# A change to a kernel

A Trainium2 kernel in raw Bass. Each change is traced through the code before it is run; then its result is given, and at the end why.

## The inputs

From the reference program:

~~~python
kernel_name = 'mk_lm_tower_d1_tok_ids1024_r4_1a863f'
~~~

The reference program's inputs, by name, type and shape:

~~~text
x: int32 [4, 512]
L0_tok_v: float32 [512, 1]
L0_tok_Wk: float32 [256, 256]
L0_tok_Wq: float32 [256, 256]
L0_tok_Wv: float32 [256, 256]
L0_attn_qkv_w: float32 [768, 256]
L0_attn_qkv_b: float32 [768]
L0_attn_out_w: float32 [256, 256]
L0_attn_out_b: float32 [256]
L0_ffn_W1: float32 [1024, 256]
L0_ffn_b1: float32 [1024]
L0_ffn_W2: float32 [256, 1024]
L0_ffn_b2: float32 [256]
L0_ffn_scale: float32 []
~~~

## The kernel

This version passes the check below. Parts that the changes do not touch are left out, as marked.

~~~python
from contextlib import ExitStack
from itertools import islice
import numpy as np
import concourse.bass as bass
from concourse import mybir
F32 = mybir.dt.float32
F32R = mybir.dt.float32r
I32 = mybir.dt.int32
ALU = mybir.AluOpType
ACT = mybir.ActivationFunctionType
AX = mybir.AxisListType
P = 128
B, T = 4, 512
D = 256
HID = 1024
HEADS, HD = 16, 16
NT = T // P
ND = D // P
NH = HID // P
GH = 4
NG = HEADS // GH
GR = GH * HD
VW = 32
MAXROW = 96
STK = MAXROW + 2
SLOTS = 3
LEAD = 24
EARLY = 3
WIDE = 44
GELUS = 4
EPS = 1e-5
PROBS = 3
RING = 2
def tower_kernel(nc, A):
    ctx = ExitStack()
    with ctx:
        def sb(name, shape, dt=F32):
            return ctx.enter_context(nc.sbuf_tensor(name, shape, dt))
        def sem(name):
            return ctx.enter_context(nc.semaphore(name))
        one_r = sb("one_r", [P, P], F32R)
        ident = one_r[:, :].bitcast(F32)
        causal = sb("causal", [P, P])
        iota_free = sb("iota_free", [P, D])
        row_id = sb("row_id", [P, ND])
        minus_half = sb("minus_half", [P, NT])
        toep = [sb(f"toep_{c}", [P, T], F32R) for c in "hl"]
        g_mat = [sb(f"g_mat_{c}", [P, ND, D], F32R) for c in "hl"]
        wvT = [sb(f"wvT_{c}", [P, ND, D], F32R) for c in "hl"]
        wqkvT = [sb(f"wqkvT_{c}", [P, ND, 3 * D], F32R) for c in "hl"]
        woT = [sb(f"woT_{c}", [P, ND, D], F32R) for c in "hl"]
        qk_bias = sb("qk_bias", [P, 4])
        v_bias = sb("v_bias", [P, D])
        out_bias = sb("out_bias", [P, D])
        b1_col = sb("b1_col", [P, NH])
        b2_row = sb("b2_row", [P, D])
        scale = sb("scale", [P, 1])
        idx_row = sb("idx_row", [P, T], I32)
        idx_col_i = sb("idx_col_i", [P, (B + 1) * NT], I32)
# ... lines 60 to 64 left out
        tok_n = sb("tok_n", [P, NT, D])
        qk = [sb(f"qk_{c}", [P, 4, T], F32R) for c in "hl"]
        h = sb("h", [P, NT, D])
        xn = sb("xn", [P, NT, D])
        xT = [sb(f"xT_{c}", [P, ND, T], F32R) for c in "hl"]
        stats = sb("stats", [P, NT, 6])
        mean_var = sb("mean_var", [P, NT, 2])
        var_eps = sb("var_eps", [P, NT])
        rstd = sb("rstd", [P, NT])
        shift = sb("shift", [P, NT])
        table_switch = sb("table_switch", [P, 1])
        k_stack = sb("k_stack", [P, SLOTS, GH * T], F32R)
        q_stack = sb("q_stack", [P, SLOTS, GH * T], F32R)
        v_ext = sb("v_ext", [P, NT, HEADS, VW])
        probs = sb("probs", [P, PROBS * GH * T])
        row_max = sb("row_max", [P, 2, GH * NT])
        neg_max = [sb(f"neg_max_{c}", [GH * NT, 2, P], F32R) for c in "hl"]
        attT = sb("attT", [P, T])
        inv_sum = sb("inv_sum", [P, NT, GH])
        odd_scaled = sb("odd_scaled", [P, ND, 8])
        hidT = [sb(f"hidT_{c}", [P, RING, T], F32R) for c in "hl"]
        def cut(pool, at, *shape):
            n = int(np.prod(shape))
            names = " ".join(f"d{i}" for i in range(len(shape)))
            sizes = {f"d{i}": s for i, s in enumerate(shape[1:], 1)}
            v = pool[:, at:at + n]
            return v if len(shape) == 1 else v.rearrange(f"p ({names}) -> p {names}", **sizes)
        mixT = xT
# ... lines 93 to 97 left out
        w2_now = [cut(pool_a, 4096, NH, D), cut(pool_a, 6144, NH, D)]
        probs_ring = probs[:, :].rearrange("p (s h n) -> p s h n", s=PROBS, h=GH)
        w1_full = probs[:, 2048:4096].rearrange("p (j n) -> p j n", j=ND)
        w2_full = probs[:, 4096:6144].rearrange("p (k n) -> p k n", k=NH)
        gelu = probs[:, 0:2048].rearrange("p (k n) -> p k n", k=GELUS)
        ident_made = attT[:, 0:P]
        rows = [hidT[c][:, 0, 0:D] for c in range(2)]
        wstage = probs[:, :]
        def pb(name, shape):
            return ctx.enter_context(nc.psum_tensor(name, shape, F32))
        bank = [pb(f"bank{n}", [P, T])[:, :] for n in range(8)]
        QG, EV, MIX = (0, 1, 2, 3), (0, 1, 2, 3), (0, 1)
        ATT_FIRST, TOK_FIRST = (2, 3, 0, 1), (2, 3, 0, 1)
        ATT, TOK = (4, 4, 4, 4), (7, 5, 6, 4)
        TOK_ORDER = (2, 3, 0, 1)
        TURN, QK, V = ((2, 3), (4, 5), (2, 3)), (4, 5, 2, 3), (2, 3)
        ODD, SUM, UP = 4, (0, 1, 6, 7), (2, 3, 4, 5)
        def max_bank(n):
            return (4 if n < LEAD else 3) + n % 3
        def scoresT_bank(n):
            return n % 3 if n < WIDE else (2, 0, 1, 3, 5)[(n - WIDE) % 5]
        idx_in = sem("idx_in")
        cols_in = sem("cols_in")
        small_loaded = sem("small_loaded")
        w_loaded = [sem(f"w_loaded{i}") for i in range(4)]
        consts = sem("consts")
        split_h, split_l = sem("split_h"), sem("split_l")
        g_made, g_split_h = sem("g_made"), sem("g_split_h")
        v_set, stacks_set = sem("v_set"), sem("stacks_set")
        idx_ready = sem("idx_ready")
        S = {n: sem(n) for n in (
            "onehot_made", "qg_sum", "mix_sum", "ev_sum", "qg_made", "mix_h", "mix_l", "ev_made",
            "att_sum", "att_masked", "att_h", "att_l", "tok_sum", "tok_made",
            "tok_eps", "tok_rstd", "tok_normed", "h_eps", "h_rstd", "h_normed", "h_shift", "rest_normed", "turned", "xT_h", "xT_l", "rows_h", "rows_l", "odd_turned", "odd_made",
            "qk_sum", "qk_h", "qk_l", "v_sum", "v_made",
            "scores", "reduced", "max_turned", "max_h", "max_l",
            "scoresT", "exped", "pv_done", "attT_made", "att_turned", "recip", "att_out",
            "bias_added", "proj_sum", "resid", "b2_added", "bcast",
            "w1_made", "w1_h", "w1_l", "w2_made", "w2_h", "w2_l",
            "hid_sum", "gelu_made", "hid_h", "hid_l", "hid_used", "out_made")}
        stack_in = [sem(f"stack_in{g}") for g in range(NG)]
        max_in = [sem(f"max_in{g}") for g in range(NG)]
        w1_in, w2_in = sem("w1_in"), sem("w2_in")
        h_free = sem("h_free")
        def seq_waits(eng, b, ahead=0):
            def wait(name, k):
                eng.wait_ge(S[name], b * COUNT[name] + (ahead * COUNT[name] + k))
            return wait
        COUNT = dict(
            onehot_made=6, qg_sum=4, mix_sum=2, ev_sum=4, qg_made=4, mix_h=2, mix_l=2, ev_made=4,
            att_sum=4, att_masked=4, att_h=4, att_l=4, tok_sum=4, tok_made=4,
            tok_eps=1, tok_rstd=1, tok_normed=4, h_eps=2, h_rstd=2, h_normed=1, h_shift=1, rest_normed=3, turned=6, xT_h=6, xT_l=6, rows_h=1, rows_l=1, odd_turned=1, odd_made=1,
            qk_sum=4, qk_h=4, qk_l=4, v_sum=2, v_made=4,
            scores=64, reduced=64, max_turned=4, max_h=4, max_l=4,
            scoresT=64, exped=64, pv_done=16, attT_made=4, att_turned=4, recip=4, att_out=4,
            bias_added=4, proj_sum=4, resid=4, b2_added=4, bcast=4,
            w1_made=4, w1_h=4, w1_l=4, w2_made=2, w2_h=2, w2_l=2,
            hid_sum=8, gelu_made=8, hid_h=8, hid_l=8, hid_used=8, out_made=4)
        def f32(ap):
            return ap.bitcast(F32)
        SPLITS = [(toep, 0, T, 0), (wvT, T, ND * D, 0), (wqkvT, 1024, ND * 3 * D, 1), (woT, 2560, ND * D, 1)]
        def flat(t):
            v = t[:]
            return v if len(v.shape) == 2 else v.rearrange("p a b -> p (a b)")
        block = ctx.enter_context(nc.Block())
        @block.sync
        def _(sp):
# ... lines 165 to 181 left out
            sp.dma_start(b2_row[:, :], A["b2"].partition_broadcast(P)).then_inc(small_loaded, 16)
            sp.dma_start(scale[:, :], A["scale"].partition_broadcast(P)).then_inc(small_loaded, 16)
            sp.sem_inc(h_free, 1)
            sp.wait_ge(S["onehot_made"], ND)
            sp.dma_start(idx_row[:, :], A["idx"][1].partition_broadcast(P)).then_inc(idx_in, 16)
            sp.wait_ge(stacks_set, 2)
            def k_rows(g):
                for slot, part in enumerate((0, 1, 0)):
                    sp.dma_start(f32(k_stack[HD * slot:HD * (slot + 1), g % SLOTS, :]),
                                 f32(qk[part][GR * (g % 2):GR * (g % 2 + 1), 2 + g // 2, :])).then_inc(stack_in[g], 16)
            def q_rows(g):
                for slot, part in enumerate((0, 0, 1)):
                    sp.dma_start(f32(q_stack[HD * slot:HD * (slot + 1), g % SLOTS, :]),
                                 f32(qk[part][GR * (g % 2):GR * (g % 2 + 1), g // 2, :])).then_inc(stack_in[g], 16)
            def first_stacks(wait):
                wait("qk_h", 1)
                wait("qk_l", 1)
                k_rows(0)
                wait("qk_h", 2)
                wait("qk_l", 2)
                q_rows(0)
                k_rows(1)
                q_rows(1)
            first_stacks(seq_waits(sp, 0))
            def sequence(b, more):
                wait = seq_waits(sp, b)
                def stack_max(g):
                    wait("max_h", g + 1)
                    wait("max_l", g + 1)
                    for part in range(2):
                        sp.dma_start(f32(q_stack[MAXROW + part:MAXROW + part + 1, g % SLOTS, :]),
                                     f32(neg_max[part][:, g % 2, :])).then_inc(max_in[g], 16)
                if more:
                    seq_waits(sp, b, 1)("onehot_made", ND)
                    sp.dma_start(idx_row[:, :], A["idx"][b + 2].partition_broadcast(P)).then_inc(idx_in, 16)
                wait("qk_h", 4)
                wait("qk_l", 4)
                k_rows(2)
                q_rows(2)
                stack_max(0)
                stack_max(1)
                wait("scoresT", GH * NT)
                k_rows(3)
                q_rows(3)
                stack_max(2)
                stack_max(3)
                wait("pv_done", NG * NT - PROBS + 1)
                sp.dma_start(w1_full, A["w1T"]).then_inc(w1_in, 16)
                wait("pv_done", NG * NT - PROBS + 2)
                sp.dma_start(w2_full, A["w2T"]).then_inc(w2_in, 16)
                if more:
                    first_stacks(seq_waits(sp, b, 1))
                for i in range(NT):
                    wait("out_made", i + 1)
                    sp.dma_start(A["out"][b, P * i:P * (i + 1), :], h[:, i, :]).then_inc(h_free, 16)
            with sp.Fori(0, B - 1) as b:
                sequence(b, True)
            sequence(B - 1, False)
            sp.wait_ge(h_free, 64 * B + 1)
        @block.gpsimd
        def _(pool):
# ... lines 243 to 266 left out
            def inverse_std(wait, norm, part, first, last):
                wait(f"{norm}_eps", part + 1)
                pool.tensor_tensor(rstd[:, first:last], var_eps[:, first:last], minus_half[:, first:last], ALU.pow)\
                    .then_inc(S[f"{norm}_rstd"], 1)
            inverse_std(seq_waits(pool, 0), "tok", 0, 0, NT)
            def sequence(b, more):
                wait = seq_waits(pool, b)
                pool.wait_ge(h_free, b * 64 + 1)
                for i in range(NT):
                    wait("tok_made", i + 1)
                    pool.tensor_tensor(h[:, i, :], tok[:, i, :], out_bias[:, :], ALU.add)\
                        .then_inc(S["bias_added"], 1)
                inverse_std(wait, "h", 0, 0, 1)
                inverse_std(wait, "h", 1, 1, NT)
                for i in range(4):
                    wait("w1_h", i + 1)
                    cols = slice(D * i, D * (i + 1))
                    pool.tensor_tensor(w1_now[1][:, :, cols], w1_full[:, :, cols], f32(w1_now[0][:, :, cols]),
                                       ALU.subtract).then_inc(S["w1_l"], 1)
                if more:
                    inverse_std(seq_waits(pool, b, 1), "tok", 0, 0, NT)
                wait("h_normed", 1)
                wait("rest_normed", NT - 1)
                for i in range(NT):
                    pool.tensor_tensor(h[:, i, :], h[:, i, :], b2_row[:, :], ALU.add)\
                        .then_inc(S["b2_added"], 1)
# ... lines 293 to 296 left out
        def _(act):
            for j in range(ND):
                act.wait_ge(g_made, j + 1)
                act.activation(g_mat[0][:, j, :], bank[j][:, 0:D], ACT.Copy).then_inc(g_split_h, 1)
            def tok_operands(wait):
                for j in range(ND):
                    for part in range(2):
                        wait("qg_sum", 2 * j + part + 1)
                        act.activation(qgT[part][:, j, :], bank[QG[2 * j + part]], ACT.Copy).then_inc(S["qg_made"], 1)
                for i in range(NT):
                    wait("ev_sum", i + 1)
                    act.activation(ev[:, i, :, :], bank[EV[i]], ACT.Copy).then_inc(S["ev_made"], 1)
            def mix_high(wait, j):
                wait("mix_sum", j + 1)
                act.activation(mixT[0][:, j, :], bank[MIX[j]], ACT.Copy).then_inc(S["mix_h"], 1)
            def tok_out(wait, n, i, banks):
                wait("tok_sum", n + 1)
                act.activation(tok[:, i, :], bank[banks[i]][:, 0:D], ACT.Copy, bias=0.001)\
                    .then_inc(S["tok_made"], 1)
            def turned_high(wait, n, j):
                wait("turned", ND * n + j + 1)
                act.activation(xT[0][:, j, :], bank[TURN[n][j]], ACT.Copy).then_inc(S["xT_h"], 1)
            def qk_high(wait, n):
                f = (2, 0, 3, 1)[n]
                wait("qk_sum", n + 1)
                act.activation(qk[0][:, f, :], bank[QK[n]], ACT.Identity, bias=qk_bias[:, f:f + 1])\
                    .then_inc(S["qk_h"], 1)
            first = seq_waits(act, 0)
            tok_operands(first)
            for j in range(ND):
# ... lines 327 to 329 left out
            for j in range(ND):
                turned_high(first, 0, j)
            act.wait_ge(small_loaded, 16 * 6)
            for n in range(4):
                qk_high(first, n)
            def sequence(b, more):
                wait, wait_next = seq_waits(act, b), seq_waits(act, b, 1)
                def max_high(g):
                    wait("max_turned", g + 1)
                    act.activation(neg_max[0][:, g % 2, :], bank[7][0:GH * NT, 0:P], ACT.Copy, scale=-1.0)\
                        .then_inc(S["max_h"], 1)
                if more:
                    tok_operands(wait_next)
                max_high(0)
                if more:
                    for j in range(ND):
                        mix_high(wait_next, j)
                for s in range(NG * NT):
                    g, kb = s // NT, s % NT
                    for i in range(GH):
                        n = GH * s + i
                        wait("scoresT", n + 1)
                        if s >= PROBS and i == 0:
                            wait("pv_done", s - PROBS + 1)
                        act.activation(probs_ring[:, s % PROBS, i, :], bank[scoresT_bank(n)], ACT.Exp,
                                       scale=float(HD) ** -0.5).then_inc(S["exped"], 1)
                        if i == 1 and kb == 2 and g + 1 < NG:
                            max_high(g + 1)
                        if i == 1 and kb == 1 and g >= 1:
                            wait("pv_done", NT * g)
                            act.activation(attT[:, :], bank[6], ACT.Copy).then_inc(S["attT_made"], 1)
                turned_high(wait, 1, 0)
                wait("pv_done", NT * NG)
                act.activation(attT[:, :], bank[6], ACT.Copy).then_inc(S["attT_made"], 1)
                act.activation(table_switch[:, 0:1], minus_half[:, 0:1], ACT.Gelu)
                turned_high(wait, 1, 1)
                if more:
                    wait("bias_added", NT)
                    for n, i in enumerate(TOK_ORDER):
                        tok_out(wait_next, n, i, TOK)
                wait("h_normed", 1)
                act.activation(rows[0], xn[:, 0, :], ACT.Copy).then_inc(S["rows_h"], 1)
                wait("h_rstd", 2)
                wait("h_shift", 1)
                for i in range(1, NT):
                    act.activation(xn[:, i, :], h[:, i, :], ACT.Identity, scale=rstd[:, i:i + 1],
                                   bias=shift[:, i:i + 1]).then_inc(S["rest_normed"], 1)
                for j in range(ND):
                    turned_high(wait, 2, j)
                def w1_high(i):
                    wait("w1_made", i + 1)
                    cols = slice(D * i, D * (i + 1))
                    act.activation(w1_now[0][:, :, cols], w1_full[:, :, cols], ACT.Copy).then_inc(S["w1_h"], 1)
                w1_high(0)
                w1_high(1)
                def w2_high(j):
                    wait("w2_made", j + 1)
                    act.activation(w2_now[0][:, j::ND, :], w2_full[:, j::ND, :], ACT.Copy).then_inc(S["w2_h"], 1)
                def hidden_high(k):
                    if k >= RING:
                        wait("hid_used", k - RING + 1)
                    act.wait_ge(S["gelu_made"], b * NH + k + 1)
                    act.activation(hidT[0][:, k % RING, :], gelu[:, k % GELUS, :], ACT.Copy).then_inc(S["hid_h"], 1)
                for k in range(NH):
                    wait("hid_sum", k + 1)
# ... lines 395 to 416 left out
        def _(dve):
            def one_hot(step, seq):
                if step < ND:
                    dve.tensor_scalar(onehotT[:, step, :], idx_row[:, :],
                                      row_id[:, step:step + 1], None, ALU.is_equal).then_inc(S["onehot_made"], 1)
                else:
                    i = step - ND
                    dve.tensor_scalar(onehot[:, i, :], iota_free[:, :], idx_col[:, bass.ds(seq * NT + i, 1)], None,
                                      ALU.is_equal).then_inc(S["onehot_made"], 1)
# ... lines 426 to 432 left out
            def weight_low(n):
                dst, at, width, _ = SPLITS[n]
                dve.wait_ge(split_h, n + 1)
                dve.tensor_tensor(flat(dst[1]), wstage[:, at:at + width], f32(flat(dst[0])), ALU.subtract)\
                    .then_inc(split_l, 1)
# ... lines 438 to 443 left out
            def mix_low(wait, j):
                wait("mix_h", j + 1)
                dve.tensor_tensor(mixT[1][:, j, :], bank[MIX[j]], f32(mixT[0][:, j, :]), ALU.subtract)\
                    .then_inc(S["mix_l"], 1)
            def att_split(wait, k, banks):
                wait("att_sum", k + 1)
                diag = bank[banks[k]][:, P * k:P * (k + 1)]
                dve.tensor_tensor(diag, diag, causal[:, :], ALU.mult).then_inc(S["att_masked"], 1)
                cols = slice(tri[k], tri[k] + T - P * k)
                wait("att_masked", k + 1)
                dve.tensor_copy(att[0][:, cols], bank[banks[k]][:, P * k:T]).then_inc(S["att_h"], 1)
                wait("att_h", k + 1)
                dve.tensor_tensor(att[1][:, cols], bank[banks[k]][:, P * k:T], f32(att[0][:, cols]),
                                  ALU.subtract).then_inc(S["att_l"], 1)
            def row_stats(wait, src, made, i):
                wait(made, i + 1)
                dve.bn_stats(stats[:, i, :], src[:, i, :])
            def variance(norm, first, last):
                dve.drain()
                for i in range(first, last):
                    dve.bn_aggr(mean_var[:, i, :], stats[:, i, :])
                dve.drain()
                dve.tensor_scalar(var_eps[:, first:last], mean_var[:, first:last, 1], EPS, None, ALU.add)\
                    .then_inc(S[f"{norm}_eps"], 1)
            def apply_norm(wait, dst, src, norm, part, first, last):
                wait(f"{norm}_rstd", part + 1)
                for i in range(first, last):
                    dve.tensor_scalar(dst[:, i, :], src[:, i, :], mean_var[:, i, 0:1], rstd[:, i:i + 1],
                                      ALU.subtract, ALU.mult).then_inc(S[f"{norm}_normed"], 1)
            def turned_low(wait, n, j):
                wait("xT_h", ND * n + j + 1)
                dve.tensor_tensor(xT[1][:, j, :], bank[TURN[n][j]], f32(xT[0][:, j, :]),
                                  ALU.subtract).then_inc(S["xT_l"], 1)
            def qk_low(wait, n):
                f = (2, 0, 3, 1)[n]
                wait("qk_h", n + 1)
                dve.scalar_tensor_tensor(out=qk[1][:, f, :], in0=bank[QK[n]],
                                         scalar=qk_bias[:, f:f + 1], in1=f32(qk[0][:, f, :]),
                                         op0=ALU.add, op1=ALU.subtract).then_inc(S["qk_l"], 1)
            def values(wait, i):
                wait("v_sum", i // 2 + 1)
                dve.tensor_tensor(
                    v_ext[:, i, :, 0:HD],
                    bank[V[i // 2]][:, D * (i % 2):D * (i % 2 + 1)].rearrange("p (h d) -> p h d", d=HD),
                    v_bias[:, :].rearrange("p (h d) -> p h d", d=HD), ALU.add).then_inc(S["v_made"], 1)
            def max_of(wait, n):
                g = n // (GH * NT)
                at = n % (GH * NT)
                wait("scores", n + 1)
                dve.reduce_max(row_max[:, g % 2, at:at + 1], bank[max_bank(n)], axis=AX.X)\
                    .then_inc(S["reduced"], 1)
            first = seq_waits(dve, 0)
            for j in range(ND):
                mix_low(first, j)
            for k in range(NT):
                att_split(first, k, ATT_FIRST)
            for i in range(NT):
# ... lines 501 to 510 left out
            for i in range(NT):
                values(first, i)
            for n in range(EARLY):
                if n < 2:
                    qk_low(first, 2 + n)
                max_of(first, n)
            weight_low(3)
            dve.wait_ge(idx_in, 32)
            for step in range(6):
                one_hot(step, 1)
            def sequence(b, more):
                wait, wait_next = seq_waits(dve, b), seq_waits(dve, b, 1)
                def max_low(g):
                    wait("max_h", g + 1)
                    dve.scalar_tensor_tensor(out=neg_max[1][:, g % 2, :], in0=bank[7][0:GH * NT, 0:P], scalar=-1.0,
                                             in1=f32(neg_max[0][:, g % 2, :]), op0=ALU.mult, op1=ALU.subtract)\
                        .then_inc(S["max_l"], 1)
                def normalise(g):
                    wait("att_turned", g + 1)
                    o = bank[7].rearrange("p (n h w) -> p n h w", n=NT, h=GH)
                    dve.reciprocal(inv_sum[:, :, :], o[:, :, :, HD]).then_inc(S["recip"], 1)
                    wait("recip", g + 1)
                    dve.tensor_tensor(
                        xn[:, :, GR * g:GR * (g + 1)].rearrange("p n (h d) -> p n h d", h=GH), o[:, :, :, 0:HD],
                        inv_sum[:, :, :].unsqueeze(3).broadcast_to([P, NT, GH, HD]), ALU.mult)\
                        .then_inc(S["att_out"], 1)
                MG = GH * NT
                for n in range(EARLY, MG + 5):
                    max_of(wait, n)
                    if n == MG + 1:
                        max_low(0)
                    if more and n >= MG + 3:
                        mix_low(wait_next, n - MG - 3)
                for n in range(MG + 5, NG * MG):
                    max_of(wait, n)
                    if n % MG == 2 and n > 2 * MG:
                        max_low(n // MG - 1)
                    if n == 3 * MG - 1:
                        normalise(0)
                normalise(1)
                max_low(NG - 1)
                if more:
                    for k in range(NT):
                        att_split(wait_next, k, ATT)
                normalise(2)
                turned_low(wait, 1, 0)
# ... lines 557 to 568 left out
                apply_norm(wait, xn, h, "h", 0, 0, 1)
                wait("rows_h", 1)
                dve.tensor_tensor(rows[1], xn[:, 0, :], f32(rows[0]), ALU.subtract).then_inc(S["rows_l"], 1)
                wait("odd_turned", 1)
                dve.tensor_scalar(odd_scaled[:, :, :], bank[ODD].rearrange("p (j n) -> p j n", n=P)[:, 0:ND, 2:18:2],
                                  scale[:, 0:1], None, ALU.mult).then_inc(S["odd_made"], 1)
                wait("h_rstd", 2)
                dve.scalar_tensor_tensor(out=shift[:, 1:NT], in0=mean_var[:, 1:NT, 0], scalar=-1.0, in1=rstd[:, 1:NT],
                                         op0=ALU.mult, op1=ALU.mult).then_inc(S["h_shift"], 1)
                wait("odd_made", 1)
                dve.wait_ge(w1_in, b * 16 + 16)
                def w1_fold(i):
                    wait("bcast", i // 2 + 1)
                    for j in range(ND):
                        last = dve.scalar_tensor_tensor(
                            out=w1_full[:, j, D * i:D * (i + 1)], in0=bank[6 + i // 2][:, D * (i % 2):D * (i % 2 + 1)],
                            scalar=odd_scaled[:, j, i:i + 1], in1=w1_full[:, j, D * i:D * (i + 1)],
                            op0=ALU.mult, op1=ALU.add)
                    last.then_inc(S["w1_made"], 1)
                def w2_fold(j):
                    for i in range(4):
                        wait("bcast", 2 + i // 2 + 1)
                        last = dve.scalar_tensor_tensor(
                            out=w2_full[:, j::ND, 64 * i:64 * (i + 1)],
                            in0=bank[i // 2][:, D * (i % 2):D * (i % 2 + 1)].rearrange("p (q r) -> p r q", r=4),
                            scalar=odd_scaled[:, j, 4 + i:5 + i], in1=w2_full[:, j::ND, 64 * i:64 * (i + 1)],
                            op0=ALU.mult, op1=ALU.add)
                    last.then_inc(S["w2_made"], 1)
                def w2_low(j):
                    wait("w2_h", j + 1)
                    dve.tensor_tensor(w2_now[1][:, j::ND, :], w2_full[:, j::ND, :], f32(w2_now[0][:, j::ND, :]),
                                      ALU.subtract).then_inc(S["w2_l"], 1)
# ... lines 601 to 652 left out
        def _(pe):
            def split_product(out, lhs, rhs, inner):
                passes = [(k, a, c) for k in range(inner) for a, c in ((0, 0), (0, 1), (1, 0))]
                for n, (k, a, c) in enumerate(passes):
                    last = pe.matmul(out, lhs(a, k), rhs(c, k), start=(n == 0), stop=(n == len(passes) - 1))
                return last
            wq = wstage[:, 3072:3584].rearrange("p (k n) -> p k n", k=ND)
            wk = wstage[:, 3584:4096].rearrange("p (k n) -> p k n", k=ND)
            pe.wait_ge(w_loaded[2], 32)
            for j in range(ND):
                for k in range(ND):
# ... lines 664 to 666 left out
            def qg_product(j, part):
                for k in range(ND):
                    last = pe.matmul(bank[QG[2 * j + part]], g_mat[part][:, k, P * j:P * (j + 1)],
                                     onehotT[:, k, :], start=(k == 0), stop=(k == ND - 1))
                last.then_inc(S["qg_sum"], 1)
            def mix_product(wait, j):
                wait("ev_made", j + 1)
                for part in range(2):
                    for k in range(NT):
                        last = pe.matmul(bank[MIX[j]][:, P * k:T], onehot[:, k, P * j:P * (j + 1)],
                                         toep[part][:, 0:T - P * k], start=(part == 0 and k == 0),
                                         stop=(part == 1 and k == NT - 1))
                last.then_inc(S["mix_sum"], 1)
            def ev_product(wait, i):
                wait("qg_made", i + 1)
                for part in range(2):
                    for k in range(ND):
                        last = pe.matmul(bank[EV[i]][:, D * part:D * (part + 1)],
                                         onehotT[:, k, P * i:P * (i + 1)], wvT[part][:, k, :],
                                         start=(k == 0), stop=(k == ND - 1))
                last.then_inc(S["ev_sum"], 1)
            def att_product(wait, k, banks):
                wait("mix_l", ND)
                split_product(bank[banks[k]][:, P * k:T], lambda a, j: mixT[a][:, j, P * k:P * (k + 1)],
                              lambda c, j: qgT[c][:, j, P * k:T], ND).then_inc(S["att_sum"], 1)
            def tok_product(wait, i, banks):
                wait("att_l", i + 1)
                split_product(bank[banks[i]][:, 0:D],
                              lambda a, k: att[a][:, tri[k] + P * (i - k):tri[k] + P * (i - k + 1)],
                              lambda c, k: ev[:, k, c, :], i + 1).then_inc(S["tok_sum"], 1)
            pe.wait_ge(split_l, ND + 2)
            pe.wait_ge(consts, 8)
            first = seq_waits(pe, 0)
            first("onehot_made", 6)
            for j in range(ND):
# ... lines 702 to 708 left out
            for k in range(NT):
                att_product(first, k, ATT_FIRST)
            for i in range(NT):
                tok_product(first, i, TOK_FIRST)
            def turn(n, src, j, wait_block=None):
                for i in range(NT):
                    if wait_block:
                        wait_block(i)
                    last = pe.transpose(bank[TURN[n][j]][:, P * i:P * (i + 1)],
                                        src[:, i, P * j:P * (j + 1)], ident[:, :])
                last.then_inc(S["turned"], 1)
            def value_products():
                for i in range(NT):
                    last = split_product(bank[V[i // 2]][:, D * (i % 2):D * (i % 2 + 1)],
                                         lambda a, k: xT[a][:, k, P * i:P * (i + 1)],
                                         lambda c, k: wqkvT[c][:, k, 2 * D:3 * D], ND)
                    if i % 2:
                        last.then_inc(S["v_sum"], 1)
            def qk_product(wait, n):
                f = (2, 0, 3, 1)[n]
                if n >= 2:
                    wait("v_made", 2 * n - 2)
                split_product(bank[QK[n]], lambda a, k: wqkvT[a][:, k, P * f:P * (f + 1)],
                              lambda c, k: xT[c][:, k, :], ND).then_inc(S["qk_sum"], 1)
            def scores_for_max(b, ahead, n):
                g, hd, i = n // (GH * NT), n // NT % GH, n % NT
                if n >= 3:
                    seq_waits(pe, b, ahead)("reduced", n - 2)
                if n % (GH * NT) == 0:
                    pe.wait_ge(stack_in[g], b * 96 + (ahead * 96 + 96))
                at = T * hd
                pe.matmul(bank[max_bank(n)], q_stack[0:80, g % SLOTS, at + P * i:at + P * (i + 1)],
                          k_stack[0:80, g % SLOTS, at:at + T], start=True, stop=True).then_inc(S["scores"], 1)
            first("tok_normed", NT)
            for j in range(ND):
                turn(0, tok_n, j)
            pe.wait_ge(split_l, ND + 3)
            pe.wait_ge(v_set, 2)
            first("xT_h", ND)
            first("xT_l", ND)
            for n in (0, 1):
                qk_product(first, n)
            value_products()
            for n in range(EARLY):
                if n < 2:
                    qk_product(first, 2 + n)
                scores_for_max(0, 0, n)
            pe.wait_ge(split_l, ND + len(SPLITS))
            def sequence(b, more):
                wait, wait_next = seq_waits(pe, b), seq_waits(pe, b, 1)
                def turn_max(g):
                    wait("reduced", GH * NT * (g + 1))
                    if g == 1:
                        wait("max_l", 1)
                    elif g >= 2:
                        wait("att_out", g - 1)
                    pe.transpose(bank[7][0:GH * NT, 0:P], row_max[:, g % 2, :], ident[:, :])\
                        .then_inc(S["max_turned"], 1)
                def scoresT_block(s, i):
                    g, kb, n = s // NT, s % NT, GH * s + i
                    if kb == 0 and i == 0:
                        pe.wait_ge(max_in[g], b * 32 + 32)
                    if n >= 3:
                        wait("exped", n - 2 if n < WIDE + 3 else n - 4)
                    if n == WIDE:
                        wait("reduced", NG * MG)
                    pe.matmul(bank[scoresT_bank(n)], k_stack[0:STK, g % SLOTS, T * i + P * kb:T * i + P * (kb + 1)],
                              q_stack[0:STK, g % SLOTS, T * i:T * (i + 1)], start=True, stop=True)\
                        .then_inc(S["scoresT"], 1)
                def weigh_values(s):
                    g, kb = s // NT, s % NT
                    if s == 0:
                        wait("reduced", LEAD)
                    wait("exped", GH * (s + 1))
                    if kb == 0 and g >= 1:
                        wait("attT_made", g)
                    for i in range(GH):
                        last = pe.matmul(bank[6][VW * i:VW * (i + 1), :], v_ext[:, kb, GH * g + i, :],
                                         probs_ring[:, s % PROBS, i, :], start=(kb == 0), stop=(kb == NT - 1))
                    last.then_inc(S["pv_done"], 1)
                def turn_out(g):
                    wait("attT_made", g + 1)
                    if g + 1 < NG:
                        wait("max_l", g + 2)
                    else:
                        wait("att_out", g)
                    for i in range(NT):
                        last = pe.transpose(bank[7][:, P * i:P * (i + 1)], attT[:, P * i:P * (i + 1)], ident[:, :])
                    last.then_inc(S["att_turned"], 1)
                MG = GH * NT
                left = iter(range(EARLY, NG * MG))
                def more_scores(count):
                    for n in islice(left, count):
                        scores_for_max(b, 0, n)
                if more:
                    wait_next("onehot_made", 6)
                    for j in range(ND):
                        for part in range(2):
                            if j:
                                wait("qk_l", 3 + part)
                            qg_product(j, part)
                            more_scores(1)
                    for i in range(NT):
                        ev_product(wait_next, i)
                        more_scores(2)
                    more_scores(MG + 1 - 15)
                    turn_max(0)
                    more_scores(2)
                    for j in range(ND):
                        mix_product(wait_next, j)
                        more_scores(1)
                    more_scores(LEAD - MG - 5)
                    wait_next("mix_l", ND)
                    wait_next("ev_made", NT)
                else:
                    wait("qk_l", 4)
                    more_scores(MG + 1 - EARLY)
                    turn_max(0)
                    more_scores(LEAD - MG - 1)
                for s in range(NG * NT):
                    g, kb = s // NT, s % NT
                    for i in range(GH):
                        scoresT_block(s, i)
                        more_scores(1)
                        if s >= 12 and i == 2:
                            weigh_values(s - 1)
                        if i == 1 and kb == 2 and g + 1 < NG:
                            turn_max(g + 1)
                        if more and i == 1 and s >= 10 and s - 10 < NT:
                            if s == 10:
                                wait("reduced", NG * MG)
                            else:
                                wait_next("att_l", s - 10)
                            att_product(wait_next, s - 10, ATT)
                    if kb == 1 and g >= 1:
                        turn_out(g - 1)
                    if 0 < s < 12:
                        weigh_values(s - 1)
                    if s == 14:
                        wait("att_out", 2)
                        if more:
                            wait_next("att_l", NT)
                        turn(1, xn, 0)
                weigh_values(NG * NT - 1)
                def project(k, i):
                    for n, (a, c) in enumerate(((0, 0), (0, 1), (1, 0))):
                        last = pe.matmul(bank[i][:, 0:D], xT[a][:, k, P * i:P * (i + 1)], woT[c][:, k, :],
                                         start=(k == 0 and n == 0), stop=(k == ND - 1 and n == 2))
                    return last
                wait("xT_h", ND + 1)
                wait("xT_l", ND + 1)
                for i in range(NT):
                    project(0, i)
                turn_out(NG - 1)
                if more:
                    tok_product(wait_next, 2, TOK)
                wait("att_out", NG)
                turn(1, xn, 1)
                if more:
                    tok_product(wait_next, 3, TOK)
                wait("xT_h", 2 * ND)
                wait("xT_l", 2 * ND)
                for i in range(NT):
                    project(1, i).then_inc(S["proj_sum"], 1)
                if more:
                    for i in (0, 1):
                        tok_product(wait_next, i, TOK)
                    wait_next("tok_made", NT)
                wait("h_normed", 1)
                for j in range(ND):
                    last = pe.transpose(bank[ODD][:, P * j:P * (j + 1)], xn[:, 0, P * j:P * (j + 1)], ident[:, :])
                last.then_inc(S["odd_turned"], 1)
                def broadcast(n):
                    for i in range(2):
                        token = 2 * (2 * n + i) + 1
                        for part in range(2):
                            last = pe.matmul(bank[(6, 7, 0, 1)[n]][:, D * i:D * (i + 1)],
                                             one_r[:, token:token + 1].broadcast_to([P, P]), rows[part],
                                             start=(part == 0), stop=(part == 1))
                    last.then_inc(S["bcast"], 1)
                wait("rows_h", 1)
                wait("rows_l", 1)
                broadcast(0)
                turn(2, xn, 0, lambda i: i and wait("rest_normed", i))
                turn(2, xn, 1)
                broadcast(1)
                broadcast(2)
                broadcast(3)
                wait("xT_h", 3 * ND)
                wait("xT_l", 3 * ND)
                def up(k):
                    if k % 2 == 0:
                        wait("w1_h", k // 2 + 1)
                        wait("w1_l", k // 2 + 1)
                    if k >= 4:
                        wait("gelu_made", k - 3)
                    split_product(bank[UP[k % 4]], lambda a, j: w1_now[a][:, j, P * k:P * (k + 1)],
                                  lambda c, j: xT[c][:, j, :], ND).then_inc(S["hid_sum"], 1)
                AHEAD = 4
                for k in range(AHEAD):
                    up(k)
                for k in range(NH):
# ... lines 911 to 926 left out
                    if more and k == 3:
                        wait_next("tok_normed", NT)
                        wait("gelu_made", 6)
                        for j in range(ND):
                            turn(0, tok_n, j)
                    if more and k == 5:
                        wait("gelu_made", NH)
                        wait_next("xT_h", ND)
                        wait_next("xT_l", ND)
                        for n in (0, 1):
                            qk_product(wait_next, n)
# ... lines 938 to 948 left out
            sequence(B - 1, False)
def _layouts(x, tok_v, tok_Wk, tok_Wq, tok_Wv, qkv_w, qkv_b, out_w, out_b, W1, b1, W2, b2, scale):
    idx = np.concatenate([np.asarray(x), np.asarray(x)[:1]])
    qkv_w, qkv_b = np.asarray(qkv_w), np.asarray(qkv_b)
# ... lines 953 to 966 left out
def kernel(**inputs):
# ... lines 968 to 974 left out
    for name, a in laid.items():
        a = np.ascontiguousarray(a)
        arrays[f"in_{name}_dram"] = a
        A[name] = nc.dram_tensor(f"in_{name}_dram", a.shape, mybir.dt.from_np(a.dtype), kind="ExternalInput").ap()
    A["out"] = nc.dram_tensor("out_dram", (B, T, D), F32, kind="ExternalOutput").ap()
# ... lines 980 to 983 left out
~~~

## The check

Each version is built for the chip and then run in the instruction-level simulator with its race detector on. The run must end, and the outputs must be finite and agree with the reference within bounds. A version can fail by a data race, a semaphore race, a deadlock, NaN or inf, wrong values, a read of memory that it has not written, or a refusal by the build. The simulator fills memory that was never written with NaN and refuses most reads of bytes that still belong to an earlier tile.

## Change 1, to the kernel above

~~~diff
--- before.py
+++ after.py
@@ -24,9 +24,14 @@
 MAXROW = 96
 STK = MAXROW + 2
 SLOTS = 3
-LEAD = 24
+MG = GH * NT
+LEAD = MG + 8
 EARLY = 3
-WIDE = 44
+STEPS = NG * NT
+ATT_STEP = 10
+NARROW = 11
+WIDE = GH * NARROW
+LAST = STEPS - 2
 GELUS = 4
 EPS = 1e-5
 PROBS = 3
@@ -77,8 +82,8 @@
         q_stack = sb("q_stack", [P, SLOTS, GH * T], F32R)
         v_ext = sb("v_ext", [P, NT, HEADS, VW])
         probs = sb("probs", [P, PROBS * GH * T])
-        row_max = sb("row_max", [P, 2, GH * NT])
-        neg_max = [sb(f"neg_max_{c}", [GH * NT, 2, P], F32R) for c in "hl"]
+        row_max = sb("row_max", [P, 2, MG])
+        neg_max = [sb(f"neg_max_{c}", [MG, 2, P], F32R) for c in "hl"]
         attT = sb("attT", [P, T])
         inv_sum = sb("inv_sum", [P, NT, GH])
         odd_scaled = sb("odd_scaled", [P, ND, 8])
@@ -108,7 +113,7 @@
         bank = [pb(f"bank{n}", [P, T])[:, :] for n in range(8)]
         QG, EV, MIX = (0, 1, 2, 3), (0, 1, 2, 3), (0, 1)
         ATT_FIRST, TOK_FIRST = (2, 3, 0, 1), (2, 3, 0, 1)
-        ATT, TOK = (4, 4, 4, 4), (7, 5, 6, 4)
+        ATT, TOK = (4,) * NT, (7, 5, 6, 4)
         TOK_ORDER = (2, 3, 0, 1)
         TURN, QK, V = ((2, 3), (4, 5), (2, 3)), (4, 5, 2, 3), (2, 3)
         ODD, SUM, UP = 4, (0, 1, 6, 7), (2, 3, 4, 5)
@@ -128,7 +133,8 @@
         S = {n: sem(n) for n in (
             "onehot_made", "qg_sum", "mix_sum", "ev_sum", "qg_made", "mix_h", "mix_l", "ev_made",
             "att_sum", "att_masked", "att_h", "att_l", "tok_sum", "tok_made",
-            "tok_eps", "tok_rstd", "tok_normed", "h_eps", "h_rstd", "h_normed", "h_shift", "rest_normed", "turned", "xT_h", "xT_l", "rows_h", "rows_l", "odd_turned", "odd_made",
+            "tok_eps", "tok_rstd", "tok_normed", "h_eps", "h_rstd", "h_normed", "h_shift", "rest_normed",
+            "turned", "xT_h", "xT_l", "rows_h", "rows_l", "odd_turned", "odd_made",
             "qk_sum", "qk_h", "qk_l", "v_sum", "v_made",
             "scores", "reduced", "max_turned", "max_h", "max_l",
             "scoresT", "exped", "pv_done", "attT_made", "att_turned", "recip", "att_out",
@@ -146,7 +152,8 @@
         COUNT = dict(
             onehot_made=6, qg_sum=4, mix_sum=2, ev_sum=4, qg_made=4, mix_h=2, mix_l=2, ev_made=4,
             att_sum=4, att_masked=4, att_h=4, att_l=4, tok_sum=4, tok_made=4,
-            tok_eps=1, tok_rstd=1, tok_normed=4, h_eps=2, h_rstd=2, h_normed=1, h_shift=1, rest_normed=3, turned=6, xT_h=6, xT_l=6, rows_h=1, rows_l=1, odd_turned=1, odd_made=1,
+            tok_eps=1, tok_rstd=1, tok_normed=4, h_eps=2, h_rstd=2, h_normed=1, h_shift=1, rest_normed=3,
+            turned=6, xT_h=6, xT_l=6, rows_h=1, rows_l=1, odd_turned=1, odd_made=1,
             qk_sum=4, qk_h=4, qk_l=4, v_sum=2, v_made=4,
             scores=64, reduced=64, max_turned=4, max_h=4, max_l=4,
             scoresT=64, exped=64, pv_done=16, attT_made=4, att_turned=4, recip=4, att_out=4,
@@ -220,14 +227,14 @@
                 q_rows(2)
                 stack_max(0)
                 stack_max(1)
-                wait("scoresT", GH * NT)
+                wait("scoresT", MG)
                 k_rows(3)
                 q_rows(3)
                 stack_max(2)
                 stack_max(3)
-                wait("pv_done", NG * NT - PROBS + 1)
+                wait("pv_done", STEPS - PROBS + 1)
                 sp.dma_start(w1_full, A["w1T"]).then_inc(w1_in, 16)
-                wait("pv_done", NG * NT - PROBS + 2)
+                wait("pv_done", STEPS - PROBS + 2)
                 sp.dma_start(w2_full, A["w2T"]).then_inc(w2_in, 16)
                 if more:
                     first_stacks(seq_waits(sp, b, 1))
@@ -336,7 +343,7 @@
                 wait, wait_next = seq_waits(act, b), seq_waits(act, b, 1)
                 def max_high(g):
                     wait("max_turned", g + 1)
-                    act.activation(neg_max[0][:, g % 2, :], bank[7][0:GH * NT, 0:P], ACT.Copy, scale=-1.0)\
+                    act.activation(neg_max[0][:, g % 2, :], bank[7][0:MG, 0:P], ACT.Copy, scale=-1.0)\
                         .then_inc(S["max_h"], 1)
                 if more:
                     tok_operands(wait_next)
@@ -344,7 +351,7 @@
                 if more:
                     for j in range(ND):
                         mix_high(wait_next, j)
-                for s in range(NG * NT):
+                for s in range(STEPS):
                     g, kb = s // NT, s % NT
                     for i in range(GH):
                         n = GH * s + i
@@ -355,11 +362,11 @@
                                        scale=float(HD) ** -0.5).then_inc(S["exped"], 1)
                         if i == 1 and kb == 2 and g + 1 < NG:
                             max_high(g + 1)
-                        if i == 1 and kb == 1 and g >= 1:
+                        if i == 0 and kb == 1 and g >= 1:
                             wait("pv_done", NT * g)
                             act.activation(attT[:, :], bank[6], ACT.Copy).then_inc(S["attT_made"], 1)
                 turned_high(wait, 1, 0)
-                wait("pv_done", NT * NG)
+                wait("pv_done", STEPS)
                 act.activation(attT[:, :], bank[6], ACT.Copy).then_inc(S["attT_made"], 1)
                 act.activation(table_switch[:, 0:1], minus_half[:, 0:1], ACT.Gelu)
                 turned_high(wait, 1, 1)
@@ -487,8 +494,8 @@
                     bank[V[i // 2]][:, D * (i % 2):D * (i % 2 + 1)].rearrange("p (h d) -> p h d", d=HD),
                     v_bias[:, :].rearrange("p (h d) -> p h d", d=HD), ALU.add).then_inc(S["v_made"], 1)
             def max_of(wait, n):
-                g = n // (GH * NT)
-                at = n % (GH * NT)
+                g = n // (MG)
+                at = n % (MG)
                 wait("scores", n + 1)
                 dve.reduce_max(row_max[:, g % 2, at:at + 1], bank[max_bank(n)], axis=AX.X)\
                     .then_inc(S["reduced"], 1)
@@ -522,7 +529,7 @@
                 wait, wait_next = seq_waits(dve, b), seq_waits(dve, b, 1)
                 def max_low(g):
                     wait("max_h", g + 1)
-                    dve.scalar_tensor_tensor(out=neg_max[1][:, g % 2, :], in0=bank[7][0:GH * NT, 0:P], scalar=-1.0,
+                    dve.scalar_tensor_tensor(out=neg_max[1][:, g % 2, :], in0=bank[7][0:MG, 0:P], scalar=-1.0,
                                              in1=f32(neg_max[0][:, g % 2, :]), op0=ALU.mult, op1=ALU.subtract)\
                         .then_inc(S["max_l"], 1)
                 def normalise(g):
@@ -534,7 +541,6 @@
                         xn[:, :, GR * g:GR * (g + 1)].rearrange("p n (h d) -> p n h d", h=GH), o[:, :, :, 0:HD],
                         inv_sum[:, :, :].unsqueeze(3).broadcast_to([P, NT, GH, HD]), ALU.mult)\
                         .then_inc(S["att_out"], 1)
-                MG = GH * NT
                 for n in range(EARLY, MG + 5):
                     max_of(wait, n)
                     if n == MG + 1:
@@ -731,10 +737,10 @@
                 split_product(bank[QK[n]], lambda a, k: wqkvT[a][:, k, P * f:P * (f + 1)],
                               lambda c, k: xT[c][:, k, :], ND).then_inc(S["qk_sum"], 1)
             def scores_for_max(b, ahead, n):
-                g, hd, i = n // (GH * NT), n // NT % GH, n % NT
+                g, hd, i = n // (MG), n // NT % GH, n % NT
                 if n >= 3:
                     seq_waits(pe, b, ahead)("reduced", n - 2)
-                if n % (GH * NT) == 0:
+                if n % (MG) == 0:
                     pe.wait_ge(stack_in[g], b * 96 + (ahead * 96 + 96))
                 at = T * hd
                 pe.matmul(bank[max_bank(n)], q_stack[0:80, g % SLOTS, at + P * i:at + P * (i + 1)],
@@ -757,12 +763,12 @@
             def sequence(b, more):
                 wait, wait_next = seq_waits(pe, b), seq_waits(pe, b, 1)
                 def turn_max(g):
-                    wait("reduced", GH * NT * (g + 1))
+                    wait("reduced", MG * (g + 1))
                     if g == 1:
                         wait("max_l", 1)
                     elif g >= 2:
                         wait("att_out", g - 1)
-                    pe.transpose(bank[7][0:GH * NT, 0:P], row_max[:, g % 2, :], ident[:, :])\
+                    pe.transpose(bank[7][0:MG, 0:P], row_max[:, g % 2, :], ident[:, :])\
                         .then_inc(S["max_turned"], 1)
                 def scoresT_block(s, i):
                     g, kb, n = s // NT, s % NT, GH * s + i
@@ -795,7 +801,6 @@
                     for i in range(NT):
                         last = pe.transpose(bank[7][:, P * i:P * (i + 1)], attT[:, P * i:P * (i + 1)], ident[:, :])
                     last.then_inc(S["att_turned"], 1)
-                MG = GH * NT
                 left = iter(range(EARLY, NG * MG))
                 def more_scores(count):
                     for n in islice(left, count):
@@ -811,13 +816,13 @@
                     for i in range(NT):
                         ev_product(wait_next, i)
                         more_scores(2)
-                    more_scores(MG + 1 - 15)
+                    more_scores(MG + 1 - EARLY - 2 * ND - 2 * NT)
                     turn_max(0)
                     more_scores(2)
                     for j in range(ND):
                         mix_product(wait_next, j)
                         more_scores(1)
-                    more_scores(LEAD - MG - 5)
+                    more_scores(LEAD - MG - 3 - ND)
                     wait_next("mix_l", ND)
                     wait_next("ev_made", NT)
                 else:
@@ -825,31 +830,31 @@
                     more_scores(MG + 1 - EARLY)
                     turn_max(0)
                     more_scores(LEAD - MG - 1)
-                for s in range(NG * NT):
+                for s in range(STEPS):
                     g, kb = s // NT, s % NT
                     for i in range(GH):
                         scoresT_block(s, i)
                         more_scores(1)
-                        if s >= 12 and i == 2:
+                        if s >= LAST and i == 2:
                             weigh_values(s - 1)
                         if i == 1 and kb == 2 and g + 1 < NG:
                             turn_max(g + 1)
-                        if more and i == 1 and s >= 10 and s - 10 < NT:
-                            if s == 10:
+                        if more and i == 1 and ATT_STEP <= s < ATT_STEP + NT:
+                            if s == ATT_STEP:
                                 wait("reduced", NG * MG)
                             else:
-                                wait_next("att_l", s - 10)
-                            att_product(wait_next, s - 10, ATT)
+                                wait_next("att_l", s - ATT_STEP)
+                            att_product(wait_next, s - ATT_STEP, ATT)
                     if kb == 1 and g >= 1:
                         turn_out(g - 1)
-                    if 0 < s < 12:
+                    if 0 < s < LAST:
                         weigh_values(s - 1)
-                    if s == 14:
+                    if s == LAST:
                         wait("att_out", 2)
                         if more:
                             wait_next("att_l", NT)
                         turn(1, xn, 0)
-                weigh_values(NG * NT - 1)
+                weigh_values(STEPS - 1)
                 def project(k, i):
                     for n, (a, c) in enumerate(((0, 0), (0, 1), (1, 0))):
                         last = pe.matmul(bank[i][:, 0:D], xT[a][:, k, P * i:P * (i + 1)], woT[c][:, k, :],
~~~

### Trace

1. The hunks in order.
 - Constants: `MG = GH * NT`, `LEAD = MG + 8`, `STEPS`, `ATT_STEP`, `NARROW`, `WIDE = GH * NARROW`, `LAST = STEPS - 2` at module level.
 - `row_max`, `neg_max` shapes spelled with `MG`.
 - `ATT = (4,) * NT`.
 - The semaphore name list and `COUNT` are re-wrapped.
 - SP: `scoresT` and `pv_done` wait values spelled with the new names.
 - ACT: `max_high` slice spelled with `MG`; `range(STEPS)`; the mid-loop `attT` copy moves from `i == 1` to `i == 0` (bank 6, `attT`, `pv_done`, `attT_made`); the final wait is `STEPS`.
 - DVE: `max_of` and `max_low` respelled; local `MG` removed.
 - PE: respelled `MG`; local `MG` removed; `more_scores` counts respelled; the switch of `weigh_values(s - 1)` from step end to `i == 2` moves from `s >= 12` to `s >= LAST`; the `att_product` steps are respelled; `turn(1, xn, 0)` at `s == LAST`.

2. Constants. GH=4, NT=4, NG=4 are defined above line 24, before `MG`. MG=16, LEAD=24, STEPS=16, ATT_STEP=10, WIDE=44, LAST=14. LEAD and WIDE keep their values, so `max_bank` and `scoresT_bank` map every n as before. `LAST` is 14 where the old code had two numbers: 12 for `weigh_values` and 14 for `turn`. Only the former moves.

3. Names. `scoresT_block` reads `MG` at `wait("reduced", NG * MG)`, and the DVE loops read it too; with both local assignments gone they resolve to the module constant. No printed line rebinds `MG`, `STEPS` or `LAST` (`last` is a different name). Parts of sequence are left out and not guessed at.

4. Counts. `MG + 1 - EARLY - 2*ND - 2*NT` = 17-3-4-8 = 2, the old 17-15 = 2. `LEAD - MG - 3 - ND` = 24-16-3-2 = 3, the old 24-16-5 = 3. In the `more` branch the emissions are 3 early + 4 + 8 + 2 + 2 + 2 + 3 = 24 = LEAD. In the other branch, 3 + 14 + 7 = 24. One more per block gives 64 after block 39 (s=9), so `wait("reduced", 64)` at s=10 follows every score matmul in PE order.

5. Re-wrapped lists: every name of the old semaphore line appears again, and `COUNT` holds the same numbers (`rest_normed=3`, `turned=6`, `xT_h=6`). `ATT` is still four 4s. Shapes are [128,2,16] and [16,2,128] as before.

6. ACT move: can the copy at `i == 0` wait for a `weigh_values` that PE issues only after a later exp?
 - s=5 (g=1): ACT does exp n=20, then `wait("pv_done", 4)`, met by `weigh_values(3)`. PE issues that at the end of s=4, after blocks 16 to 19; it waits `exped` 16, which ACT gives at the end of its s=3. PE reaches block 20 only afterwards. Met.
 - s=9: `pv_done` 8 from `weigh_values(7)`, issued at the end of s=8, which needs `exped` 32 from s=7. Met.
 - s=13: `pv_done` 12 from `weigh_values(11)`. Under the new switch, s=12 satisfies `0 < s < LAST`, so it is issued at the end of s=12 and waits `exped` 48 (ACT s=11). PE gets there because block 51 needs `exped` 47. ACT's exp 52 itself needs block 52, which PE issues after `weigh_values(11)`. No cycle.

7. Which `weigh_values` calls are made? s=1..13 at step end give 0..12; s=14 and 15 at `i == 2` give 13 and 14; the trailing call gives 15. All sixteen occur once, in order. `pv_done` reaches 16.

8. Does the later `weigh_values` stall the probs ring? ACT at step s waits `pv_done` s-2, that is `weigh_values(s-3)`.
 - s=12: `weigh_values(9)`, at the end of PE step 10.
 - s=13: `weigh_values(10)`, end of step 11.
 - s=14: `weigh_values(11)`, end of step 12.
 - s=15: `weigh_values(12)`, end of step 13.
 PE blocks with n >= 47 wait `exped` n-4: block 55 needs 51, block 56 needs 52, block 59 needs 55. Each is an exp at least one full block behind. At s=14, `weigh_values(13)` waits `exped` 56, the last exp of s=13, whose blocks are all issued. At s=15, `weigh_values(14)` waits 60, likewise.

9. Step 13 now has a new order on PE: blocks 52 to 55 with `att_product(3)` at i=1, then `turn_out(2)`, then `weigh_values(12)`. Formerly `weigh_values(12)` came before `turn_out(2)`. `turn_out(2)` waits `attT_made` 3 and `max_l` 4. The former is ACT's copy at s=13, i=0, released by `pv_done` 12 (step 6). The latter is `max_low(3)`, after `normalise(1)` on DVE, needing `max_h` 4. ACT does that at s=10 after `turn_max(3)`, which waits `att_out` 2. `normalise(1)` needs `att_turned` 2 from `turn_out(1)` at s=9. That one waits `max_l` 3, given by DVE at n=50 with `max_h` 3 from ACT's s=6. All lie behind s=13.

10. DVE must also pass `att_split(3)` before `normalise(2)`: `att_product(3)` is at s=13, i=1, ahead of `turn_out(2)`, and waits `att_l` 3 from `att_split(2)`, fed at s=12. At s=14 PE waits `att_out` 2 and `att_l` 4; both follow from issued work. In the final sequence the `att_l` wait is absent, and `att_out` 2 is already needed at s=10.

11. Bank 6: could PE write it while ACT copies? `weigh_values(4g)` waits `attT_made` g before its `start=True` matmul. ACT's read waits `pv_done` 4g, and no further bank 6 write comes until that release. This holds for g=1,2,3 with the new positions: `weigh_values(12)` at the end of s=13 still carries `wait("attT_made", 3)`.

12. `attT` overwrite: at s=9 ACT writes it again while `turn_out(0)` had read it at PE s=5. `pv_done` 8 comes from a PE matmul issued after that transpose. The Trainium skill's TensorE page says matmuls start and complete in program order, so the wait covers the read. At s=13, `pv_done` 12 comes after `turn_out(1)` (s=9). The final copy waits 16, after `turn_out(2)`.

13. Bank 7: `turn_out(2)` writes it after `max_l` 4, so `max_low(3)` has read it. `max_high(3)` read it before that, through `max_h`. `normalise(2)` waits `att_turned` 3, and `turn_out(3)` waits `att_out` 3. Unaltered.

14. Reuse of `probs` for weights: `w1_full` covers columns 2048 to 4095, ring slot 1, last read by `weigh_values(13)`; SP waits `pv_done` 14. `w2_full` is slot 2, last read by step 14; SP waits 15. Since the numbering of `pv_done` is intact, both hold. The slot-0 stacks that group 3 uses are refilled only after `qk_h` of the next sequence, behind all of these blocks.

15. Weighing. Only two orders change: the `attT` copy is one exp earlier, and `weigh_values(11)` and `weigh_values(12)` move to step ends. No data, bank or count changes. The riskiest access is ACT's read of bank 6 at s=13, i=0, where a late `weigh_values(11)` would deadlock; it is closed by `if 0 < s < LAST: weigh_values(s - 1)` at s=12, before block 52. The forecast is a pass.

Verdict before the run: it passes the check (chance of passing: 95 in 100).

### Result

The version passed the check.

## Why change 1 passed

A near version failed with a data race:

~~~text
PsumBankConflict: PSUM bank conflict (core 0): PE WRITE(bank4) and the earlier DVE READ(bank4) both use PSUM bank 4, partitions 0-31, and nothing orders them: the earlier instruction is DVE instruction #84 and engine PE is only synchronized with DVE instructions through #82.
Prior Instruction I-1359 : DVE TensorReduce wait:S[scores]>=R[DVE_tmp_1356] out=[dt.float32@row_max_set+24:[[32, 128], [1, 1]]] in=[dt.float32@bank4_set:[[512, 128], [1, 512]]] op=AluOpType.max axis=AxisListType.X  update:S[reduced]++1
[cut]
~~~

From that version to this one (the hunks that bear on the fault; 17 others are left out):

~~~diff
--- before.py
+++ after.py
@@ -25,7 +25,12 @@
 STK = MAXROW + 2
 SLOTS = 3
-LEAD = 25
+MG = GH * NT
+LEAD = MG + 8
 EARLY = 3
-WIDE = 44
+STEPS = NG * NT
+ATT_STEP = 10
+NARROW = 11
+WIDE = GH * NARROW
+LAST = STEPS - 2
 GELUS = 4
 EPS = 1e-5
~~~

The easiest break is the bank rotation in `max_bank`: `(4 if n < LEAD else 3) + n % 3`. A score matmul waits only for `reduced` n - 2, so the previous two reduces (n - 2 and n - 1) may still be reading.

With `LEAD = MG + 8` = 24, scores 21 to 26 use banks 4, 5, 6, 3, 4, 5. Score 25 rewrites bank 4 after waiting `reduced` 23, which covers the reduce of 21. Score 26 rewrites bank 5 after `reduced` 24, which covers 22.

The near version has `LEAD = 25`. Score 24 then goes to bank 4 (4 + 0) and score 25 also to bank 4 (3 + 1). The message's reduce writes `row_max_set+24`, that is g % 2 = 1 and column 8: score 24. Its read is DVE #84, while PE is synchronized only through #82. That fits `reduced` 23, the reduce of 22. The PE write is likely the score 25 matmul, since its text is cut.

The deciding rule comes from the code's wait distance and the message; the PSUM page agrees that two engines in one bank and quadrant must be ordered. `LEAD` keeps its old value in the change. The moved `attT` copy and `weigh_values` calls keep their waits.

The trace in hindsight. The forecast was right. Step 2 decided the point that the near version breaks: it computed LEAD=24 and noted that `max_bank` maps every n as before, though it did not work out why 24 is needed. Steps 6 to 12 closed the real moves: `pv_done` 12 comes from `weigh_values(11)` at the end of s=12, and `weigh_values(12)` still waits `attT_made` 3.

The result settles the doubts about a cycle at s=13 and about bank 6 and `attT` for the simulated run; a chip run is not run. No deciding step rested on left-out lines.

To carry over. When a constant also picks the point where a rotating PSUM bank map shifts, list the banks for the indices around the shift and check each reuse against the distance that the matmul's wait covers.
